# A change to a kernel

A Trainium2 kernel in raw Bass. Each change is traced through the code before it is run; then its result is given, and at the end why.

## The inputs

From the reference program:

~~~python
kernel_name = 'mk_gnn_preln_d1_gnn_r8_646952'
_drawn_inputs = setup_inputs
def setup_inputs(seed: int=0):
    np.random.seed(seed)
    _w = jnp.asarray
    def _rec_inputs():
        import jax
        import jax.numpy as jnp
        _gk = jax.random.key(seed)
        x = -0.000202 + 1 * jax.random.normal(jax.random.fold_in(_gk, 1), (12500, 64), jnp.float32)
        src = jax.random.randint(jax.random.fold_in(_gk, 2), (200000,), 0, 12500, jnp.int32)
        dst = jax.random.randint(jax.random.fold_in(_gk, 3), (200000,), 0, 12500, jnp.int32)
        _o = jnp.argsort(dst, stable=True)
        src = src[_o]
        dst = dst[_o]
        edge_attr_64 = -8.16379e-05 + 0.999858 * jax.random.normal(jax.random.fold_in(_gk, 12), (200000, 64), jnp.float32)
        return (x, src, dst, edge_attr_64)
    x, src, dst, edge_attr_64 = _rec_inputs()
    def _L0_gnn_setup():
        import jax, jax.numpy as jnp
        import numpy as np
        N_NODES = 12500
        N_EDGES = 200000
        IN_SIZE = 64
        OUT_SIZE = 64
        N_HEADS = 2
        NEG_SLOPE = 0.2
        BN_EPS = 1e-05
        key = jax.random.key(seed)
        ks = jax.random.split(key, 8)
        atom = jax.random.normal(ks[0], (N_NODES, IN_SIZE), dtype=jnp.float32)
        bond = jax.random.normal(ks[1], (N_EDGES, IN_SIZE), dtype=jnp.float32)
        W = jax.random.normal(ks[2], (IN_SIZE, OUT_SIZE * N_HEADS), dtype=jnp.float32) * 0.1
        attn_l = jax.random.normal(ks[3], (N_HEADS, OUT_SIZE), dtype=jnp.float32) * 0.1
        attn_r = jax.random.normal(ks[4], (N_HEADS, OUT_SIZE), dtype=jnp.float32) * 0.1
        bn_gamma = jnp.ones((OUT_SIZE,), dtype=jnp.float32)
        bn_beta = jnp.zeros((OUT_SIZE,), dtype=jnp.float32)
        src = jax.random.randint(ks[5], (N_EDGES,), 0, N_NODES, dtype=jnp.int32)
        dst = jax.random.randint(ks[6], (N_EDGES,), 0, N_NODES, dtype=jnp.int32)
        return {'atom': atom, 'bond': bond, 'W': W, 'attn_l': attn_l, 'attn_r': attn_r, 'bn_gamma': bn_gamma, 'bn_beta': bn_beta, 'src': src, 'dst': dst}
    _L0_gnn_all = _L0_gnn_setup()
    _L0_gnn_in = {k: v for k, v in _L0_gnn_all.items() if k in ('W', 'attn_l', 'attn_r', 'bn_gamma', 'bn_beta')}
    del _L0_gnn_all
    return {'x': x, 'src': src, 'dst': dst, 'edge_attr_64': edge_attr_64, 'L0_gnn_W': _L0_gnn_in['W'], 'L0_gnn_attn_l': _L0_gnn_in['attn_l'], 'L0_gnn_attn_r': _L0_gnn_in['attn_r'], 'L0_gnn_bn_gamma': _L0_gnn_in['bn_gamma'], 'L0_gnn_bn_beta': _L0_gnn_in['bn_beta']}
def setup_inputs(seed=0):
    import zlib
    import numpy as np
    out = dict(_drawn_inputs(seed))
    spreads = {'L0_gnn_bn_gamma': (1.0, 0.2), 'L0_gnn_bn_beta': (0.0, 0.1)}
    factors = {}
    for name, (base, spread) in spreads.items():
        noise = np.random.default_rng([zlib.crc32(name.encode()), seed]).standard_normal(out[name].shape)
        drawn = base * np.exp(spread * noise) if base else spread * noise
        out[name] = jnp.asarray(drawn.astype(out[name].dtype))
    for name, factor in factors.items():
        out[name] = (out[name] * factor).astype(out[name].dtype)
    return out
~~~

## The kernel

This version passes the check below. Parts that the changes do not touch are left out, as marked.

~~~python
import concourse.bass as bass
from concourse import mybir
from contextlib import ExitStack
N, E, F, H = 12500, 200000, 64, 2
P = 128
EPP = 2
GROUP = P * EPP
WIN = 32
CG = 16
CT = CG * EPP
NQ = 4
GQ, TQ = CG // NQ, CT // NQ
RAW = 2
# ... lines 14 to 16 left out
NCH = -(-E // CHUNK)
NGR = -(-E // GROUP)
NGP = NCH * CG
RP = 112
RG = NGP // RP
assert RP * RG == NGP
# ... lines 23 to 25 left out
FH = F + H
# ... lines 27 to 29 left out
EPAD = NGP * GROUP
# ... lines 31 to 36 left out
BIG = 1.0e37
NEG_SLOPE, LN_EPS, BN_EPS = 0.2, 1e-5, 1e-5
# ... lines 39 to 57 left out
COL_BUFS = 4
# ... lines 59 to 85 left out
def gnn_kernel(nc, x, src, dst, ea, w_l, gb_l, src_l, src_q, src_c, dst_l, dst_pad, dst_n, dst_r, base_l, base_q, base_o, ea_t, out):
    f32, i32, u8 = mybir.dt.float32, mybir.dt.int32, mybir.dt.uint8
    ALU, ACT, AX = mybir.AluOpType, mybir.ActivationFunctionType, mybir.AxisListType
    def view(ap, dims, off=0):
        return bass.AP(ap.tensor, ap.offset + off, [list(ap.ap[0])] + [list(d) for d in dims])
    with ExitStack() as ctx:
        def sb(name, shape, dt=f32):
            return ctx.enter_context(nc.sbuf_tensor(name, shape, dt))
        def sem(name):
            return ctx.enter_context(nc.semaphore(name))
        h_tab = nc.dram_tensor("h_tab", (N, FH), f32, kind="Internal").ap()
# ... lines 97 to 101 left out
        GS, ES, BS = CT * FH, CT * F1, CG // 2 * GROUP
        XR = GS + ES + BS
        work = sb("work", [P, XR + NZ * NR * F])
        assert XR <= NZ * NR * F and (NCH - 1) % 2 == 0 and EPP * NH == N
        gat = [view(work[:, :], [[CG * FH, EPP], [FH, CG], [1, FH]], i * XR) for i in range(2)]
# ... lines 107 to 111 left out
        HALF = F // H
# ... lines 113 to 126 left out
        elh = sb("elh", [P, 2, EPP, H, CG])
        offs = sb("offs", [P, P], i32)
        coffs, coffs_t, coffs_u = (sb(n, [P, EPP * P], i32) for n in ("coffs", "coffs_t", "coffs_u"))
        row_tile = sb("row_tile", [P, ROW_BUFS, FH])
        cols = sb("cols", [P, COL_BUFS, H, P])
        col_w = sb("col_w", [P, H, H, CG])
        raw_mv = sb("raw_mv", [P, 2, EPP, CG])
        ident = sb("ident", [P, P])
        ones = sb("ones", [P, P])
        iota_i = sb("iota_i", [P, WIN], i32)
        part_i = sb("part_i", [P, 1], i32)
        part = sb("part", [P, 1])
        zero1 = sb("zero1", [P, 1])
        wlr = sb("wlr", [P, 2 * H])
        wlr2 = sb("wlr2", [P, EPP * 2 * H])
        wpair = sb("wpair", [P, CG // 2, H, CG])
        wb = sb("wb", [P, H, F])
        flag = sb("flag", [P, 1], i32)[BP:BP + 1]
        flag_n = sb("flag_n", [P, 2])[BP:BP + 1]
# ... lines 146 to 165 stand in the diff
        carry = sb("carry", [R2, 2, R2])
        cin, cout = (carry[0:1, i, :].rearrange("p (h g) -> p h g", h=H) for i in range(2))
        cc = sb("cc", [R2, 2, R2])
        fmax = sb("fmax", [1, H, 1])
        fdif = sb("fdif", [1, H])
        fexp = sb("fexp", [1, H])
        rden = sb("rden", [P, NR, H])
        zw = sb("zw", [P, NR, H, F])
        zn = sb("zn", [P, 2, NR, F])
        stats = sb("stats", [P, NZ * BN6 + 3])
        raw_stats = sb("raw_stats", [P, 2])
        pre = stats[:, PRE * BN6:PRE * BN6 + 3]
        fold = sb("fold", [P, 2, P])
        eps1 = sb("eps1", [P, 1])
        col = sb("col", [P, 9])
        BOTH, MU, AVG, DEV, VAR, STD, SCALE, SHIFT = (slice(a, b) for a, b in ((0, 2), (2, 3), (3, 4), (4, 5), (5, 6), (6, 7),
                                                                              (7, 8), (8, 9)))
        xln = view(accf, [[F, NB], [1, F]])
        tln = view(accf, [[F, NB], [1, F]], NB * F)
        GW = GROUP + 1
        hrow = view(accf, [[FH, NB], [1, FH]], 2 * NB * F)
        o = 2 * NB * F + NB * FH
# ... lines 188 to 209 left out
        base_b, base_4 = lend(NGP).bitcast(i32), lend(NCH, NB4).bitcast(i32)
# ... lines 211 to 229 left out
        g_dstf, g_dup, g_h, g_ea, g_er = piece(1), piece(1), piece(FH), piece(F), piece(H)
# ... lines 231 to 234 left out
        p_s = ctx.enter_context(nc.psum_tensor("p_s", [P, 512], f32))
        p_m = ctx.enter_context(nc.psum_tensor("p_m", [P, 512], f32))
        p_r = ctx.enter_context(nc.psum_tensor("p_r", [P, 512], f32))
        p_q = ctx.enter_context(nc.psum_tensor("p_q", [P, 512], f32))
        po = [ctx.enter_context(nc.psum_tensor(f"po{i}", [P, 512], f32)) for i in range(2)]
        sT_ps = p_s[0:R2, 0:GROUP]
# ... lines 241 to 244 left out
        sL = p_r[0:R2, 0:GROUP]
        drow = p_r[0:R2, 0:GROUP + 2]
        mx_ps = p_r[0:R2, GROUP:2 * GROUP]
# ... lines 248 to 268 left out
        gat_in = [[sem(f"gat_in{q}_{k}") for k in range(NQ)] for q in range(2)]
# ... lines 270 to 316 left out
        elh_ok = sem("elh_ok")
        scores_made = sem("scores_made")
        scores_ok = sem("scores_ok")
# ... lines 320 to 369 left out
        def base_regs(c, g0, g1, which=mybir.EngineType.DVE):
            return list(nc.values_load_multi_w_load_instructions(
                bases[0:1, c * CG + g0:c * CG + g1], engines=[which], min_val=0, max_val=N,
# ... lines 373 to 378 left out
            return [(g, min(g + 4, groups_in(c))) for g in range(0, groups_in(c), 4)]
        def sum_home(c, g):
            if c < NCH - 1:
                return po[g // 8], (g % 8) * H * WIN
            return (po[0], po[1], pt[1], p_s)[g // 4], (g % 4) * H * WIN
        SUMS = 2 * (NCH - 1) + len(sums_of(NCH - 1))
        def tiles_of(c, k):
            return [(j, g) for g in range(k * GQ, (k + 1) * GQ) for j in range(EPP)
                    if (c * CG + g) * GROUP + j * P < E
                    and (j, g) not in row_tiles(c) + col_tiles(c)]
        def far_regs(c, o0, o1):
            return nc.values_load_multi_w_load_instructions(
                offs[c:c + 1, o0:o1], engines=[mybir.EngineType.SP], min_val=0, max_val=(N - 1) * FH * 4,
                skip_runtime_bounds_check_because="src and dst hold numbers of nodes")[1]
        col_batches = [(c, j, r0) for c in range(NCH) for j, g in col_tiles(c) for r0 in range(0, P, COL_BATCH)]
        assert len(col_batches) <= COL_ROUND * (NCH - COL_FIRST)
        def col_regs(c, o0, o1, which):
            return nc.values_load_multi_w_load_instructions(
# ... lines 397 to 402 stand in the diff
            eng.wait_ge(flag_ok, 1)
            r = nc.values_load(flag, engines=[which], min_val=0, max_val=1)
            return eng.If(r != 0)
        def z_bank(b):
            return {NZ - 4: po[0], NZ - 3: pt[0], NZ - 1: po[0]}.get(b, p_q)
        assert z_upto(NCH - 2) == NZ - 4
        def z_turned(b):
            return z_bank(b)[:, NR * H * F1:NR * H * F1 + NP_]
        def z_seen(c):
            return list(range(z_upto(c - 2), z_upto(c - 1)))
        HT = [(i, min(i + 4, NB // EPP)) for i in range(0, NB // EPP, 4)]
        HT_OF = [[n for n, (i, _) in enumerate(HT) if b0 <= i * EPP < b1] for b0, b1 in QS]
        assert all(EPP * HT[n][1] <= b1 for ns, (_, b1) in zip(HT_OF, QS) for n in ns)
        def hT(n):
            if n % 4 < 2:
                return view(onehot[:, :, :], [[NP_, 4], [1, NP_]], (n % 2) * 4 * P)
            return view(cols[:, :, :, :], [[NP_, 4], [1, NP_]], (n % 2) * 4 * P)
# ... lines 420 to 425 left out
        def _(sp):
            sp.dma_start(srcI[:, 0:RAW], src_l[:, 0:RAW]).then_inc(src0_in, 16)
            sp.dma_start(srcI[:, RAW:NCH], src_l[:, RAW:NCH]).then_inc(src_in, 16)
            sp.dma_start(drw_i[0:RP], bass.AP(dst_pad.tensor, 1, [[GROUP, RP], [RP * GROUP, RG], [1, GW]])).then_inc(drw_in, 16)
            def load_bond(c):
                if c >= 2:
                    sp.wait_ge(bond_turned, NQ * (c - 1))
# ... lines 433 to 443 left out
            sp.dma_start(base_b, bass.AP(base_l.tensor, 0, [[0, P], [1, NGP]])).then_inc(base_in, 16)
# ... lines 445 to 468 left out
            def load_rows(c, part):
                b0 = sum(BATCHES) * (c - ROW_FIRST + 1) + part * BATCHES[0]
                for n, r0 in batches[b0:b0 + BATCHES[part]]:
                    if n >= ROW_BUFS:
                        sp.wait_ge(e_ok, NQ * (ROW_CHUNKS[n - ROW_BUFS] + 1))
                    for p, r in enumerate(far_regs(ROW_CHUNKS[n], r0, r0 + BATCH), r0):
                        sp.dma_start(row_tile[p:p + 1, n % ROW_BUFS, :].bitcast(u8),
                                     h_bytes[bass.ds(r, FH * 4)].rearrange("(o f) -> o f", o=1)
# ... lines 477 to 479 left out
            sp.wait_ge(ertab_in, 48)
            for i in range(4):
                sp.wait_ge(hT_out[i], 32 * len(HT[i::4]))
            for i in range(H):
                sp.dma_start(hT_cols[:, i, :], hT_tab[i * HALF:(i + 1) * HALF, :]).then_inc(cols_table_in, 16)
            sp.wait_ge(offs_ok, 1)
            sp.wait_ge(htab_in, 32)
            for c in range(1, NCH):
                if c >= ROW_FIRST - 1:
                    sp.wait_ge(sums_made, 2 * (c - 1))
                    load_rows(c, 0)
                load_dst(c)
                if c + 1 < NCH:
                    load_bond(c + 1)
                if c >= ROW_FIRST - 1:
                    sp.wait_ge(p_turned, c)
                    load_rows(c, 1)
# ... lines 497 to 503 stand in the diff
            with if_flag(sp, ENG.SP):
                sp.wait_ge(q_init, 1)
                sp.dma_start(state_tab.rearrange("(p b) c -> p b c", p=GT), view(g_init, [[0, N // GT], [1, SROW]])
                             ).then_inc(q_cleared, 16)
                with sp.Fori(0, E // GT) as i:
                    sp.wait_ge(q_free, i + 1)
                    for t, sm, a in ((g_src, q_src, src), (g_dst, q_dst, dst)):
                        sp.dma_start(t, a[bass.ds(i * GT, GT)].rearrange("(p o) -> p o", o=1)).then_inc(sm, 16)
                    row = dst[bass.ds(i * GT, GT)]
                    sp.dma_start(g_row_i, row.rearrange("(o e) -> o e", o=1).broadcast_to([GT, GT])).then_inc(q_row, 16)
                    sp.dma_start(g_ea, ea[bass.ds(i * GT, GT), :]).then_inc(q_ea, 16)
                sp.wait_ge(q_free, E // GT + 1)
                with sp.Fori(0, N // GT) as b:
                    sp.wait_ge(q_state_turned, b + 1)
                    sp.dma_start(g_old, state_tab[bass.ds(b * GT, GT), :]).then_inc(q_state_in, 16)
            for i, (b0, b1) in enumerate(OUT):
                sp.wait_ge(y_ok, 1 + [t1 for _, t1 in TURN].index(b1))
# ... lines 521 to 524 left out
        def _(pool):
            nc.gpsimd.iota(part_i[:, :], [[1, 1]], base=0, channel_multiplier=1).then_inc(const_ok, 1)
            nc.gpsimd.memset(ident[:, :], 0.0).then_inc(const_ok, 1)
            nc.gpsimd.iota(iota_i[:, :], [[1, WIN]], base=0, channel_multiplier=0).then_inc(const_ok, 1)
            pool.wait_ge(const_ok, 3)
            nc.gpsimd.affine_select(out=ident[:, :], in_=ident[:, :], compare_op=ALU.not_equal, fill=1.0, base=0,
# ... lines 531 to 536 left out
            def keep_step(c, at):
                if c >= LEAD:
                    keep_step_late(c, at)
                elif c == RAW + 2:
# ... lines 541 to 546 left out
                elif c == RAW + 1:
                    if at == 4:
                        pool.wait_ge(scores_made, c - 2)
# ... lines 550 to 555 left out
                elif c == RAW:
                    if at == 15:
                        pool.wait_ge(own_turned, 1)
                    elif at == 22:
                        pool.wait_ge(er_added, 1)
                    elif at == 28:
                        pool.wait_ge(e_ok, NQ * RAW)
                elif c == RAW - 1 and 3 <= at <= 24 and at % 3 == 0:
                    pool.wait_ge(hT_ok, len(HT) - (25 - at) // 2)
            def keep_step_late(c, at):
                last = c == NCH - 1
                if at == 1:
                    pool.wait_ge(sums_made, 2 * (c - 1))
                elif at == (13 if last else 17):
                    pool.wait_ge(p_turned, c - (c == LEAD or last))
                elif last and at == 22:
                    pool.wait_ge(sums_made, 2 * c)
            def gather(c, k):
# ... lines 574 to 579 stand in the diff
                    pool.indirect_dma_start(out=row, out_offset=None, in_=x if c < RAW else h_tab,
                                            in_offset=bass.IndirectOffsetOnAxis(ap=srcI[:, c, j, g:g + 1], axis=0)
                                            ).then_inc(gat_in[q][k], 16)
            pool.wait_ge(src0_in, 16)
            for k in range(NQ):
                gather(0, k)
            for k in range(NQ):
                gather(1, k)
            pool.wait_ge(er_idx_in, 16)
            pool.wait_ge(ertab_in, 48)
            er_runs = er_tab.rearrange("(n o) -> n o", o=1)
            for q in range(NOG):
                n = min(P, NGP - q * P)
                pool.indirect_dma_start(out=er_run[0:n, q].rearrange("p n h -> p (n h)"), out_offset=None, in_=er_runs,
                                        in_offset=bass.IndirectOffsetOnAxis(ap=er_idx[0:n, q:q + 1], axis=0)
                                        ).then_inc(own_in, 16)
            pool.wait_ge(src_in, 16)
            pool.wait_ge(htab_in, 32)
            for c in range(RAW, NCH):
                for k in range(NQ):
# ... lines 600 to 625 left out
        def _(act):
# ... lines 627 to 651 left out
            def raw_squares(c):
                act.wait_ge(raw_centred, c + 1)
                nc.scalar.activation(prod, gat[c][:, :, :, 0:F], ACT.Square).then_inc(raw_squared, 1)
# ... lines 655 to 695 left out
            def load_cols(c):
                b0 = COL_ROUND * (c - COL_FIRST + 2)
                for cc, j, r0 in col_batches[b0:b0 + COL_BATCHES[0]]:
                    n = cols_upto(cc - 1) + j
                    if n >= COL_BUFS:
                        act.wait_ge(cols_read, n - COL_BUFS + 1)
                    for i, r in enumerate(col_regs(cc, j * P + r0, j * P + r0 + COL_BATCH, ENG.Activation), r0):
                        copied = nc.scalar.activation(view(cols[0:HALF, n % COL_BUFS, 0, i:i + 1], [[P, H]]),
                                                      view(acc[CP:P, 0, bass.ds(r, 1)], [[NACC, H]]), ACT.Copy)
                    copied.then_inc(cols_ok, 1)
# ... lines 706 to 759 left out
        def _(pe):
            mm = nc.tensor.matmul
            def z_block(b, made, kept):
# ... lines 763 to 765 left out
                for r in range(NR):
                    for hd in range(H):
                        c0 = (r * H + hd) * F1
                        m = mm(z_bank(b)[0:NP_, c0:c0 + F1], view(acc[0:F1, hd, 0:1], [[NR, NP_]], b * ZBL + r),
                               wz[:, hd, :], start=True, stop=True)
                m.then_inc(made, 1)
            def z_turn(b, read, turned):
                pe.wait_ge(read, b + 1)
                nc.tensor.transpose(z_turned(b), zn[0:NP_, b % 2].rearrange("p r f -> p (r f)"), ident[0:NP_, 0:NP_]
                                    ).then_inc(turned, 1)
            def er_table():
                for n, (i0, i1) in enumerate(HT):
# ... lines 778 to 780 left out
                    for i in range(i0, i1):
                        m = nc.tensor.transpose(ht_bank(n)[:, i - i0, :],
                                                xln[0:NP_, EPP * i:EPP * (i + 1), :].rearrange("p b f -> p (b f)"),
                                                ident[0:NP_, 0:NP_])
# ... lines 785 to 788 left out
            def er_of(n):
                pe.wait_ge(hT_ok, n + 1)
                for i in range(*HT[n]):
                    m = mm(p_s[0:NP_, i * EPP * 2 * H:(i + 1) * EPP * 2 * H], hT(n)[:, i - HT[n][0], :], wlr2[:, :],
# ... lines 793 to 796 left out
            for i in range(H):
                m = mm(wb_ps[:, i * F:(i + 1) * F], wB[:, i, :], ident[0:F, 0:F], start=True, stop=True)
            m.then_inc(wl_turned, 1)
            er_table()
            def turn(c, k):
                n = NQ * c + k
# ... lines 803 to 806 left out
                if k == NQ - 1 and col_tiles(c):
                    pe.wait_ge(cols_ok, col_batches_upto(c)[0])
                    pe.wait_ge(cols_dve_ok, col_batches_upto(c)[1])
                for j in range(EPP):
                    for i in range(2):
                        at = (j * 2 + i) * P
                        m = nc.tensor.transpose(pt[n % 2][:, at:at + P], bt[c % 2][:, 2 * k + i, j * P:(j + 1) * P], ident[:, :])
                        if (j, GQ * k + 2 * i) in col_tiles(c):
                            for h in range(H):
                                m = mm(pt[n % 2][:, at + h * HALF:at + (h + 1) * HALF],
                                       cols[0:HALF, (cols_upto(c - 1) + j) % COL_BUFS, h, :], ident[0:HALF, 0:HALF],
                                       start=False, stop=True, skip_group_check=True)
                m.then_inc(bond_turned, 1)
            def bond_scores(c):
                if c:
                    pe.wait_ge(scores_ok, c)
                for i in range(CG // 2):
                    m = mm(sT_ps, wpair[:, i, :, :].rearrange("p h g -> p (h g)"), bt[c % 2][:, i, :],
                           start=(i == 0), stop=False, skip_group_check=True)
                m.then_inc(bond_scored, 1)
            def col_scores(c):
                for j, g in col_tiles(c):
                    for i in range(H):
                        m = mm(sT_ps[:, j * P:(j + 1) * P], col_w[0:HALF, i, :, :].rearrange("p h g -> p (h g)"),
                               cols[0:HALF, (cols_upto(c - 1) + j) % COL_BUFS, i, :], start=False, stop=False,
                               skip_group_check=True)
                    m.then_inc(cols_read, 1)
            def own_turn():
                pe.wait_ge(own_in, 16 * NOG)
                for q in range(NOG):
                    n, cs = min(P, NGP - q * P), min(OC, NCH - q * OC)
                    for a in range(CG // NB4):
                        for hd in range(H):
                            c0 = q * OWC + hd * OC * NB4
                            m = mm(po[0][a * WIN:(a + 1) * WIN, c0:c0 + cs * NB4], er_run[0:n, q, :, hd],
                                   view(ident[0:n, :], [[CG, cs], [1, NB4]], a * NB4), start=True, stop=True)
                m.then_inc(own_turned, 1)
            def near_scores(c):
                pe.wait_ge(near_ok, c + 1)
                for b in range(NB4):
                    m = mm(sT_ps, er_st[:, b, :, :].rearrange("p h g -> p (h g)"), ohT[:, b, :], start=False, stop=False,
# ... lines 848 to 856 stand in the diff
            turn(0, 0)
            turn(0, 1)
            pe.wait_ge(er_ok, 1)
            bond_scores(0)
            turn(0, 2)
            turn(0, 3)
            pe.wait_ge(odd_ok, 1)
            mm(odd_ps, ones[0:RP, :], odd_n[0:RP, 0:1], start=True, stop=True).then_inc(odd_sum, 1)
            turn(1, 0)
            turn(1, 1)
            own_turn()
            near_scores(0)
            turn(1, 2)
            turn(1, 3)
            def chunk(c):
                new_z = range(z_upto(c - 1), z_upto(c)) if c >= LAG else range(0)
                if c == NCH - 1:
                    pe.wait_ge(sums_added, 2 * c)
# ... lines 875 to 879 left out
                if c == NCH - 1:
                    pe.wait_ge(e_ok, NQ * c + NQ - 1)
                    z_block(NZ - 3, z_made, zT_ok)
                    z_block(NZ - 2, z_made, zT_ok)
                if RAW <= c + 1 < NCH:
# ... lines 885 to 888 left out
                mm(fb_ps, ones[0:1, 0:F1], fexp[:, :], start=True, stop=True).then_inc(open_all, 1)
                pe.wait_ge(p_ok, c + 1)
                for j in range(EPP):
                    m = nc.tensor.transpose(p_e[:, :, j, :], pT[:, j * P:(j + 1) * P], ident[0:R2, 0:R2])
                m.then_inc(p_turned, 1)
                if RAW <= c + 1 < NCH:
# ... lines 895 to 902 left out
                pe.wait_ge(e_ok, NQ * (c + 1))
                for i, (g0, g1) in enumerate(sums_of(c)):
                    if g0 == 0 or c == NCH - 1:
                        pe.wait_ge(scaled_ok, c + 1 + i)
                    if c and g0 % 8 == 0:
                        pe.wait_ge(sums_added, 2 * (c - 1) + g0 // 8 + 1)
                    for g in range(g0, g1):
                        bank, w0 = sum_home(c, g)
                        for j in range(EPP):
                            m = mm(bank[0:F1, w0:w0 + H * WIN], edge[c % 2][:, j, g, :],
# ... lines 913 to 915 left out
                if c + 1 < NCH:
                    if c + 1 < RAW:
                        bond_scores(c + 1)
                    near_scores(c + 1)
                if RAW <= c + 1 < NCH:
# ... lines 921 to 935 left out
            with if_flag(pe, ENG.PE):
                closing()
                with pe.Fori(0, E // GT) as i:
                    pe.wait_ge(q_diag, i + 1)
                    mm(p_s[0:GT, 0:H * GT], ones[0:GT, 0:GT], g_diag.rearrange("p h e -> p (h e)"),
                       start=True, stop=True).then_inc(q_scores, 1)
                    pe.wait_ge(q_terms, i + 1)
                    mm(p_m[0:GT, 0:H * F1], g_same, g_u.rearrange("p h f -> p (h f)"),
                       start=True, stop=True).then_inc(q_sum, 1)
                pe.sem_inc(q_state_turned, 1)
                with pe.Fori(0, N // GT) as b:
                    pe.wait_ge(q_state_in, b * 16 + 16)
                    pe.wait_ge(q_state_ok, b + 1)
                    for hd in range(H):
                        m = mm(p_r[0:F1, hd * GT:(hd + 1) * GT], g_old[:, H + hd * F1:H + (hd + 1) * F1],
                               ident[0:GT, 0:GT], start=True, stop=True)
# ... lines 952 to 959 left out
            mm(p_s[:, 0:2], fold[:, 0, :], col[:, BOTH], start=True, stop=True)
            mm(p_s[:, 2:3], fold[:, 1, :], col[:, 0:1], start=True, stop=True).then_inc(bn_sum, 1)
            for n, (b0, b1) in enumerate(TURN):
# ... lines 963 to 965 left out
                for b in range(b0, b1):
                    m = nc.tensor.transpose(out_banks[n % len(out_banks)][0:NP_, (b - b0) * NR * F:(b - b0 + 1) * NR * F],
                                            view(accf, [[NZ, NP_]], b), ident[:, :])
                m.then_inc(z_back, 1)
        @block.vector
        def _(dve):
            v = nc.vector
            done = [v_steps, 0]
            def step(ins):
                done[1] += 1
                ins.then_inc(done[0], 1)
                dve.wait_ge(done[0], done[1])
            def also(ins):
                done[1] += 1
                ins.then_inc(done[0], 1)
# ... lines 981 to 990 left out
            step(v.memset(ends[:, :, :], 0.0))
            step(v.memset(carry[:, :, :], 0.0))
# ... lines 993 to 997 left out
            step(v.memset(tail_in[:, :, 0:1], -BIG))
            step(v.memset(head_in[:, :, CG:CG + 1], -BIG))
            for q in range(2):
                step(v.memset(edge[q][:, :, :, F:F1], 1.0))
            def rows_of(c, k):
                q, g0, g1 = c % 2, GQ * k, GQ * (k + 1)
                if k < NQ - 1 or not row_tiles(c):
                    return [(gat[q][:, :, g0:g1, :], slice(0, EPP), g0, g1)]
                n = ROW_CHUNKS.index(c) % ROW_BUFS
                if c == NCH - 1:
                    g = row_tiles(c)[0][1]
                    return [(gat[q][:, :, g0:g, :], slice(0, EPP), g0, g),
                            (row_tile[:, n:n + 1, :].unsqueeze(2), slice(0, 1), g, g + 1)]
                return [(gat[q][:, 0:1, g0:g1, :], slice(0, 1), g0, g1),
                        (gat[q][:, 1:2, g0:g1 - 1, :], slice(1, 2), g0, g1 - 1),
                        (row_tile[:, n:n + 1, :].unsqueeze(2), slice(1, 2), g1 - 1, g1)]
            def make_e(c, k):
                q = c % 2
                dve.wait_ge(gat_in[q][k], 16 * gathers_upto(c, k))
# ... lines 1017 to 1025 stand in the diff
                    added = v.tensor_tensor(edge[q][:, js, g0:g1, 0:F], rows_h[:, :, :, 0:F],
                                            turned[:, js, g0 - GQ * k:g1 - GQ * k, :], ALU.add)
                added.then_inc(e_ok, 1)
                fresh = [jg for jg in col_tiles(c + 2) if jg not in col_tiles(c)] if k == NQ - 1 and c + 2 < NCH else []
                if fresh:
                    dve.wait_ge(e_ok, NQ * (c + 1))
                    dve.wait_ge(elh_ok, NQ * (c + 1))
                    for j, g in fresh:
                        step(v.memset(gat[q][:, j, g, :], 0.0))
            per_row = [[CG, EPP], [1, CG], [0, F]]
            def centred(c):
                h = gat[c][:, :, :, 0:F]
                for k in range(NQ):
                    dve.wait_ge(gat_in[c][k], 16 * gathers_upto(c, k))
                step(v.tensor_reduce(g_mean, h, AX.X, ALU.add))
                step(v.tensor_scalar(far_m, g_mean, 1.0 / F, None, ALU.mult))
                step(v.tensor_tensor(h, h, view(far_m, per_row), ALU.subtract))
                signal(raw_centred)
            def normalised(c):
                h = gat[c][:, :, :, 0:F]
                dve.wait_ge(raw_squared, c + 1)
                step(v.tensor_reduce(g_var, prod, AX.X, ALU.add))
                step(v.tensor_scalar(g_var, g_var, 1.0 / F, LN_EPS, ALU.mult, ALU.add))
# ... lines 1049 to 1052 left out
            def scored(c):
                h = gat[c][:, :, :, 0:F]
                for hd in range(H):
                    step(v.tensor_tensor(prod, h, view(wb_ps[:, hd * F:(hd + 1) * F], [[0, EPP], [0, CG], [1, F]]),
                                         ALU.mult))
                    step(v.tensor_reduce(gat[c][:, :, :, F + hd], prod, AX.X, ALU.add))
            def centre(i):
                b0, b1 = QS[i]
                dve.wait_ge(x_in[i], 32)
                step(v.tensor_reduce(ln_a[0:NP_, b0:b1], xln[0:NP_, b0:b1], AX.X, ALU.add))
# ... lines 1063 to 1066 left out
            def variance(i):
                b0, b1 = QS[i]
                dve.wait_ge(ln_squared, i + 1)
                step(v.tensor_reduce(ln_a[0:NP_, b0:b1], xln[0:NP_, b0:b1], AX.X, ALU.add))
                step(v.tensor_scalar(ln_a[0:NP_, b0:b1], ln_a[0:NP_, b0:b1], 1.0 / F, LN_EPS, ALU.mult, ALU.add))
# ... lines 1072 to 1082 left out
            for i, ab in enumerate((alb, arb)):
                step(v.tensor_tensor(wtmp[:, :], Wd[:, :], ab[:, :], ALU.mult))
                step(v.tensor_reduce(wlr[:, i * H:(i + 1) * H], wtmp[:, :].rearrange("p (h d) -> p h d", h=H), AX.X, ALU.add))
# ... lines 1086 to 1112 left out
            for a in range(CG // NB4):
                w = slice(a * WIN, (a + 1) * WIN)
                step(v.tensor_scalar(tgt[w], base_4[w].rearrange("p c b -> p (c b)"), part[w], float(-a * WIN),
                                     ALU.add, ALU.add))
            dve.wait_ge(drw_in, 16)
            step(v.tensor_tensor(odd, drw_i[0:RP, :, 1:GW], drw_i[0:RP, :, 0:GROUP], ALU.is_lt))
            step(v.tensor_reduce(odd_n[0:RP, 0:1], odd, AX.XY, ALU.add))
            step(v.tensor_tensor(wide[0:RP], drw_i[0:RP, :, GROUP - 1], drw_i[0:RP, :, 0], ALU.subtract))
            step(v.tensor_scalar(wide[0:RP], wide[0:RP], float(WIN), None, ALU.is_ge))
            step(v.tensor_reduce(odd_n[0:RP, 1:2], wide[0:RP], AX.X, ALU.add))
            step(v.tensor_tensor(odd_n[0:RP, 0:1], odd_n[0:RP, 0:1], odd_n[0:RP, 1:2], ALU.add))
# ... lines 1124 to 1128 left out
            step(v.tensor_copy(hrow[0:NP_, :, F:FH], view(p_s[0:NP_, :], [[2 * H, NB], [1, H]])))
            signal(er_ok)
            scored(0)
            for k in range(NQ):
# ... lines 1133 to 1135 left out
            def penalties(c):
                dve.wait_ge(drow_in, 16 * (c + 1))
                step(v.tensor_copy(drow, drow_i[:, :]))
                v.tensor_tensor(pen[:, :], drow_i[:, 1:GROUP + 2], drow[:, 0:GROUP + 1], ALU.not_equal).then_inc(drow_free, 1)
                own = drow[:, 1:GROUP + 1]
                also(v.tensor_scalar(pen_first[:, :], own, drow[:, 1:2], -BIG, ALU.not_equal, ALU.mult))
                also(v.tensor_scalar(pen_last[:, :], own, drow[:, GROUP:GROUP + 1], -BIG, ALU.not_equal, ALU.mult))
                also(v.tensor_scalar(ends[:, LINKF, 0:1], drow[:, GROUP:GROUP + 1], drow[:, 0:1], -BIG,
                                     ALU.not_equal, ALU.mult))
                step(v.tensor_scalar(ends[:, LINKB, 0:1], drow[:, 1:2], drow[:, GROUP + 1:GROUP + 2], -BIG,
                                     ALU.not_equal, ALU.mult))
                dve.wait_ge(drow_free, c + 1)
                step(v.tensor_scalar(pen[:, :], pen[:, :], -BIG, None, ALU.mult))
                step(v.tensor_copy(view(ends[:, CONNF, :], [[(CONNB - CONNF) * R2, 2], [1, 1]]), view(pen[:, :], [[GROUP, 2], [1, 1]])))
# ... lines 1150 to 1152 left out
            def make_near(c):
                dve.wait_ge(near_in, 16 * (c + 1))
                also(v.tensor_tensor(ohT, ohT_i[:, :, :], view(tgt[:, c * NB4:(c + 1) * NB4], [[1, NB4], [0, GROUP]]),
# ... lines 1156 to 1159 left out
            step(v.tensor_scalar(offs[0:NCH, :], offs[0:NCH, :], float(FH * 4), None, ALU.mult))
# ... lines 1161 to 1184 left out
            for k in range(NQ):
                make_e(1, k)
            dve.wait_ge(ident_ok, 1)
            step(v.tensor_tensor(fold[:, 0, :].rearrange("p (r f) -> p r f", r=NR), view(ident[:, :], [[0, NR], [1, F]]),
                                 view(ident[:, :], [[0, NR], [1, F]], F), ALU.add))
            step(v.tensor_scalar(fold[:, 0, :], fold[:, 0, :], 1.0 / NR, None, ALU.mult))
            step(v.tensor_tensor(fold[:, 1, :], ident[:, :], fold[:, 0, :], ALU.subtract))
# ... lines 1192 to 1195 left out
            step(v.scalar_tensor_tensor(node, t, -float(NB), node, ALU.mult, ALU.add))
            step(v.tensor_scalar(u, node, 0.0, None, ALU.is_lt))
            step(v.tensor_tensor(t, t, u, ALU.subtract))
            step(v.scalar_tensor_tensor(node, u, float(NB), node, ALU.mult, ALU.add))
            step(v.tensor_scalar(u, node, 1, None, ALU.bitwise_and))
            step(v.tensor_scalar(node, node, 1, None, ALU.logical_shift_right))
            step(v.scalar_tensor_tensor(t, node, float(NP_), t, ALU.mult, ALU.add))
            step(v.scalar_tensor_tensor(node, u, float(NH), t, ALU.mult, ALU.add))
            signal(coffs_ok)
            def z_block(b, made, read, turned):
# ... lines 1206 to 1214 left out
                v.tensor_tensor(zb, n[:, :, 0, :], n[:, :, 1, :], ALU.add).then_inc(read, 1)
            def z_stat(b, kept):
                dve.wait_ge(kept, b + 1)
                at = b * BN6 + (3 if b >= PRE else 0)
                also(v.bn_stats(stats[:, at:at + BN6], zT[:, b, :]))
            def z_stat_halves(b):
                dve.wait_ge(zT_ok, b + 1)
                at = b * BN6 + (3 if b >= PRE else 0)
                for r in range(NR):
                    also(v.bn_stats(stats[r * F:(r + 1) * F, at:at + BN6], acc[0:F, r, b * NP_:(b + 1) * NP_]))
            def pre_stats():
                dve.wait_ge(done[0], done[1])
                step(v.bn_aggr(raw_stats[:, :], stats[:, 0:PRE * BN6]))
                also(v.tensor_copy(pre[:, 1:2], raw_stats[:, 0:1]))
                also(v.tensor_scalar(pre[:, 2:3], raw_stats[:, 1:2], float(PRE * NP_), None, ALU.mult))
            last_base = []
            def load_cols(c, i):
# ... lines 1232 to 1234 left out
                for cc, j, r0 in col_batches[b0:b0 + 1]:
                    n = cols_upto(cc - 1) + j
                    if n >= COL_BUFS:
                        dve.wait_ge(cols_read, n - COL_BUFS + 1)
                    for i, r in enumerate(col_regs(cc, j * P + r0, j * P + r0 + COL_BATCH, ENG.DVE), r0):
                        copied = v.tensor_copy(view(cols[0:HALF, n % COL_BUFS, 0, i:i + 1], [[P, H]]),
                                               view(acc[CP:P, 0, bass.ds(r, 1)], [[NACC, H]]))
                    copied.then_inc(cols_dve_ok, 1)
            def chunk(c):
                last = c == NCH - 1
                if last:
                    base = last_base
                    z_block(NZ - 4, z_made, z_ok, zT_made)
                    make_e(c, NQ - 2)
                    make_e(c, NQ - 1)
                else:
                    if c >= RAW:
                        make_e(c, NQ - 1)
                    for b in z_seen(c):
                        z_block(b, z_made, z_ok, zT_made)
# ... lines 1255 to 1268 stand in the diff
                for hd in range(H):
                    also(v.tensor_tensor_scan(tail_in[:, hd, 1:CG + 1], rw(LINKF, hd), rw(TAILC, hd),
                                              tail_in[:, hd, 0:1], ALU.add, ALU.max))
                    (step if hd else also)(v.tensor_tensor_scan(view(head_in[:, hd, :], [[-1, CG]], CG - 1),
                                              view(rw(LINKB, hd), [[-1, CG]], CG - 1),
                                              view(rw(HEADC, hd), [[-1, CG]], CG - 1), -BIG, ALU.add, ALU.max))
                also(v.tensor_tensor(cin, tail_in[:, :, 0:CG],
                                     rows[0:1, CONNF, :].rearrange("p (h g) -> p h g", h=H), ALU.add))
                step(v.tensor_tensor(cout, head_in[:, :, 1:CG + 1],
                                     rows[0:1, CONNB, :].rearrange("p (h g) -> p h g", h=H), ALU.add))
                step(v.tensor_tensor(fmax[:, :, :], cin[:, :, 0:1], head_in[:, :, 0:1], ALU.max))
# ... lines 1280 to 1287 stand in the diff
                    z_block(NZ - 3, z_made, z_ok, zT_made)
                else:
                    also(v.tensor_copy(tail_in[:, :, 0:1], tail_in[:, :, CG:CG + 1]))
                    base += base_regs(c, 4, 8)
                if RAW <= c + 1 < NCH:
                    make_e(c + 1, 0)
                if last:
                    z_stat(NZ - 5, zT_ok)
                dve.wait_ge(p_turned, c + 1)
                if c:
                    dve.wait_ge(sums_made, 2 * c)
                if last:
                    for g0, g1 in sums_of(c):
                        for j in range(EPP):
                            t0, n = j * CG + g0, g1 - g0
                            part_ok = v.tensor_tensor(scaled[:, t0:t0 + n, :, :], view(onehot[:, t0:t0 + n, :], [[WIN, n], [0, H], [1, WIN]]),
                                                      view(p_m[:, t0:t0 + 1], [[1, n], [CT, H], [0, WIN]]), ALU.mult)
                        part_ok.then_inc(scaled_ok, 1)
# ... lines 1306 to 1319 left out
                if RAW <= c + 1 < NCH - 1:
# ... lines 1321 to 1329 left out
                also(v.tensor_tensor(at, at, fb_ps.unsqueeze(2), ALU.mult))
                for i, (g0, g1) in enumerate(sums_of(c)):
                    dve.wait_ge(sums_made, 2 * c + i + 1)
                    for g in range(g0, g1):
                        at = acc[0:F1, :, bass.ds(base[g], WIN)]
                        bank, w0 = sum_home(c, g)
                        added = v.tensor_tensor(at, at, bank[0:F1, w0:w0 + H * WIN].rearrange("p (h w) -> p h w", h=H),
                                                ALU.add)
                        if i and g == g0:
# ... lines 1339 to 1341 left out
                        if g + 1 < g1:
                            also(added)
# ... lines 1344 to 1347 left out
                    if g1 == 8 and RAW <= c + 1 < NCH:
# ... lines 1349 to 1364 left out
            with if_flag(dve, ENG.DVE):
# ... lines 1366 to 1368 left out
                run(v.memset(g_init[:, 0:H], -BIG))
# ... lines 1370 to 1372 left out
                with dve.Fori(0, E // GT) as i:
# ... lines 1374 to 1378 left out
                    run(v.tensor_scalar(g_apart, g_row, g_dstf, -BIG, ALU.not_equal, ALU.mult))
# ... lines 1380 to 1382 left out
                    run(v.scalar_tensor_tensor(g_to, g_dup, float(N), g_dstf, ALU.mult, ALU.add))
                    dve.wait_ge(q_h, i * 16 + 16)
                    dve.wait_ge(q_ea, i * 16 + 16)
                    run(v.tensor_tensor(g_e[:, 0:F], g_h[:, 0:F], g_ea, ALU.add))
                    for hd in range(H):
                        run(v.tensor_tensor(g_prod, g_e[:, 0:F], wb[0:GT, hd, :], ALU.mult))
                        run(v.tensor_reduce(g_s[:, hd:hd + 1], g_prod, AX.X, ALU.add))
                    dve.wait_ge(q_er, i * 16 + 16)
                    run(v.tensor_tensor(g_s, g_s, g_er, ALU.add))
                    run(v.scalar_tensor_tensor(g_s, g_s, NEG_SLOPE, g_s, ALU.mult, ALU.max))
                    for hd in range(H):
                        run(v.tensor_scalar(g_diag[:, hd, :], ident[0:GT, 0:GT], g_s[:, hd:hd + 1], None, ALU.mult))
                    signal(q_diag)
                    dve.wait_ge(q_scores, i + 1)
                    run(v.tensor_tensor(g_sb, p_s[0:GT, 0:H * GT].rearrange("p (h e) -> p h e", h=H),
                                        view(g_apart, [[0, H], [1, GT]]), ALU.add))
# ... lines 1399 to 1410 left out
                    for hd in range(H):
                        c0 = H + hd * F1
                        run(v.scalar_tensor_tensor(g_new[:, c0:c0 + F1], g_old[:, c0:c0 + F1], g_ex[:, H + hd:H + hd + 1],
                                                   p_m[0:GT, hd * F1:(hd + 1) * F1], ALU.mult, ALU.add))
# ... lines 1415 to 1439 left out
            v.scalar_tensor_tensor(col[:, VAR], col[:, DEV], col[:, DEV], col[:, AVG], ALU.mult, ALU.add).then_inc(bn_step, 1)
# ... lines 1441 to 1444 left out
            v.scalar_tensor_tensor(col[:, SHIFT], col[:, SCALE], col[:, MU], gb[:, 1:2], ALU.mult, ALU.add).then_inc(bn_ok, 1)
            dve.wait_ge(xres_in, 32)
            for n, (b0, b1) in enumerate(TURN):
                dve.wait_ge(z_back, n + 1)
                v.scalar_tensor_tensor(xres[0:NP_, b0:b1], view(out_banks[n % len(out_banks)][0:NP_, :],
                                                                [[NR * F, b1 - b0], [1, NR * F]]), 0.0,
                                       xres[0:NP_, b0:b1], ALU.max, ALU.add).then_inc(y_ok, 1)
_INS = ["x", "src", "dst", "edge_attr_64"]
def kernel(**inputs):
# ... lines 1454 to 1483 left out
    base_p[:NGP] = lay["base_l"]
# ... lines 1485 to 1496 left out
~~~

## The check

Each version is built for the chip and then run in the instruction-level simulator with its race detector on. The run must end, and the outputs must be finite and agree with the reference within bounds. A version can fail by a data race, a semaphore race, a deadlock, NaN or inf, wrong values, a read of memory that it has not written, or a refusal by the build. The simulator fills memory that was never written with NaN and refuses most reads of bytes that still belong to an earlier tile. The race detector takes semaphore waits and drains, with what follows from them, as order. Queue order serves between TensorE's matmuls and transposes, except in the row-tile case below; on another engine it does not order a compute instruction's write after an earlier compute instruction's read, whatever the distance. It also counts as data races, when nothing orders them, two engines on one PSUM bank and 32-partition quadrant, reads included; two matmuls from different row tiles of one tiling mode into one bank and quadrant; and two Pool instructions in which different Q7 cores both read or both write the same 16 partitions, the cores being counted from each operand's start partition. A wait on an engine's compute instruction covers its earlier compute instructions. Most reads of SBUF or PSUM bytes last written under another tensor's name are refused, padding included.

## Change 1, to the kernel above

~~~diff
--- before.py
+++ after.py
@@ -146,20 +146,22 @@
         wz = sb("wz", [F1, H, F1])
         gb = sb("gb", [P, 2])
         R2 = H * CG
-        s_low = sb("s_low", [R2, GROUP])
         sdif = sb("sdif", [R2, GROUP])
         pT = sb("pT", [R2, GROUP])
         drow_i = sb("drow_i", [R2, GROUP + 2], i32)
         pen = sb("pen", [R2, GROUP + 1])
         pen_first = sb("pen_first", [R2, GROUP])
         pen_last = sb("pen_last", [R2, GROUP])
-        lanes = sb("lanes", [P, max(3 * GROUP, NGP)])
-        scans = lanes[0:R2, 0:2 * GROUP]
-        fw, bw = scans[:, 0:GROUP], scans[:, GROUP:2 * GROUP]
-        mx = lanes[0:R2, 2 * GROUP:3 * GROUP]
+        TAILC, CONNF, LINKF, CONNB, LINKB, HEADC = range(6)
+        ENDS0 = GROUP
+        HEAD0 = ENDS0 + HEADC * R2
+        MX0 = HEAD0 + GROUP
+        lanes = sb("lanes", [P, max(MX0 + GROUP, NGP)])
+        fw = lanes[0:R2, ENDS0 - GROUP + 1:ENDS0 + 1]
+        bw = lanes[0:R2, HEAD0:HEAD0 + GROUP]
+        mx = lanes[0:R2, MX0:MX0 + GROUP]
+        ends = lanes[0:R2, ENDS0:ENDS0 + 6 * R2].rearrange("p (i r) -> p i r", i=6)
         bases = lanes[BP:BP + 1, 0:NGP].bitcast(i32)
-        TAILC, HEADC, CONNF, LINKF, CONNB, LINKB = range(6)
-        ends = sb("ends", [R2, 6, R2])
         rows = sb("rows", [R2, 6, R2])
         tail_in = sb("tail_in", [1, H, CG + 1])
         head_in = sb("head_in", [1, H, CG + 1])
@@ -397,6 +399,8 @@
                 coffs[c:c + 1, o0:o1], engines=[which], min_val=0, max_val=N - 1,
                 skip_runtime_bounds_check_because="src and dst hold numbers of nodes")[1]
         h_bytes = h_tab.rearrange("n f -> (n f)").bitcast(u8)
+        def scores_copied(c):
+            return c < RAW or c == NCH - 1
         def gathers_upto(c, k):
             return sum(len(tiles_of(i, k)) for i in range(c % 2, c + 1, 2))
         def if_flag(eng, which):
@@ -497,7 +501,7 @@
             sp.wait_ge(zT_ok, Z_IN)
             sp.dma_start(zT[F:P, 0:Z_IN, :], view(acc[0:F, 1, :], [[NP_, Z_IN], [1, NP_]])).then_inc(z_packed, 16)
             sp.wait_ge(sums_made, 2 * (NCH - 1))
-            sp.wait_ge(elh_ok, NQ * NCH)
+            sp.wait_ge(elh_ok, NQ * (RAW + 1))
             for p0, p1 in zip(PS, PS[1:]):
                 sp.dma_start(xres[p0:p1], x.rearrange("(p b r) f -> p b (r f)", p=NP_, r=NR)[p0:p1]).then_inc(xres_in, 16)
             sp.wait_ge(sums_added, SUMS)
@@ -574,6 +578,7 @@
                 q = c % 2
                 if c >= 2:
                     pool.wait_ge(e_ok, NQ * (c - 2) + k + 1)
+                    pool.wait_ge(scores_made, c - 1)
                 for n, (j, g) in enumerate(tiles_of(c, k), EPP * GQ * k):
                     keep_step(c, n)
                     row = gat[q][:, j, g, 0:F] if c < RAW else gat[q][:, j, g, :]
@@ -848,9 +853,16 @@
                            skip_group_check=True)
                 m.then_inc(er_added, 1)
             def far_scores(c):
-                pe.wait_ge(elh_ok, NQ * (c + 1))
+                q = c % 2
+                if scores_copied(c):
+                    pe.wait_ge(elh_ok, NQ * (RAW + 1 if c == NCH - 1 else c + 1))
+                else:
+                    for k in range(NQ):
+                        pe.wait_ge(gat_in[q][k], 16 * gathers_upto(c, k))
                 for j in range(EPP):
-                    m = mm(sT_ps[:, j * P:(j + 1) * P], elh[:, c % 2, j, :, :].rearrange("p h g -> p (h g)"), ident[:, :],
+                    row_scores = (elh[:, q, j, :, :] if scores_copied(c)
+                                  else gat[q][:, j, :, F:FH].rearrange("p g h -> p h g"))
+                    m = mm(sT_ps[:, j * P:(j + 1) * P], row_scores, ident[:, :],
                            start=False, stop=True, skip_group_check=True)
                 m.then_inc(scores_made, 1)
             pe.wait_ge(hT_ok, len(HT))
@@ -1017,9 +1029,11 @@
                 if k == NQ - 1 and row_tiles(c):
                     n = ROW_CHUNKS.index(c)
                     dve.wait_ge(rows_in[n % ROW_BUFS], 16 * rows_due(n))
-                for rows_h, js, g0, g1 in rows_of(c, k):
-                    copied = v.tensor_copy(elh[:, q, js, :, g0:g1], rows_h[:, :, :, F:FH].rearrange("p j g h -> p j h g"))
-                copied.then_inc(elh_ok, 1)
+                if scores_copied(c):
+                    for rows_h, js, g0, g1 in rows_of(c, k):
+                        copied = v.tensor_copy(elh[:, q, js, :, g0:g1],
+                                               rows_h[:, :, :, F:FH].rearrange("p j g h -> p j h g"))
+                    copied.then_inc(elh_ok, 1)
                 dve.wait_ge(bond_turned, NQ * c + k + 1)
                 turned = pt[k % 2][:, :].rearrange("p (j g f) -> p j g f", j=EPP, g=GQ)
                 for rows_h, js, g0, g1 in rows_of(c, k):
@@ -1255,14 +1269,11 @@
                     make_onehot(c)
                     base = base_regs(c, 0, 4)
                 dve.wait_ge(scores_made, c + 1)
-                step(v.tensor_scalar(s_low[:, :], sT_ps, NEG_SLOPE, None, ALU.mult))
-                v.tensor_tensor(sL, sT_ps, s_low[:, :], ALU.max).then_inc(scores_ok, 1)
+                v.scalar_tensor_tensor(sL, sT_ps, NEG_SLOPE, sT_ps, ALU.mult, ALU.max).then_inc(scores_ok, 1)
                 dve.wait_ge(scores_ok, c + 1)
-                also(v.tensor_tensor_scan(fw, pen[:, 0:GROUP], sL, -BIG, ALU.add, ALU.max))
+                step(v.tensor_tensor_scan(fw, pen[:, 0:GROUP], sL, -BIG, ALU.add, ALU.max))
                 step(v.tensor_tensor_scan(view(bw, [[-1, GROUP]], GROUP - 1), view(pen[:, :], [[-1, GROUP]], GROUP),
-                                          view(sL, [[-1, GROUP]], GROUP - 1), -BIG, ALU.add, ALU.max))
-                step(v.tensor_copy(view(ends[:, TAILC, :], [[(HEADC - TAILC) * R2, 2], [1, 1]]),
-                                   view(scans[:, :], [[1, 2], [1, 1]], GROUP - 1)))
+                                          view(fw, [[-1, GROUP]], GROUP - 1), -BIG, ALU.add, ALU.max))
                 step(v.transpose(rows[:, :, :].rearrange("p i r -> p (i r)"), ends[:, :, :].rearrange("p i r -> p (i r)")))
                 def rw(i, hd):
                     return rows[0:1, i, hd * CG:(hd + 1) * CG]
@@ -1280,8 +1291,7 @@
                 step(v.tensor_tensor(fdif[:, :], cin[:, :, 0], fmax[:, :, 0], ALU.subtract))
                 signal(open_diff)
                 also(v.transpose(cc[:, :, :].rearrange("p i r -> p (i r)"), carry[:, :, :].rearrange("p i r -> p (i r)")))
-                step(v.tensor_tensor(mx_ps, fw, bw, ALU.max))
-                step(v.scalar_tensor_tensor(mx_ps, pen_first[:, :], cc[:, 0, 0:1], mx_ps, ALU.add, ALU.max))
+                step(v.scalar_tensor_tensor(mx_ps, pen_first[:, :], cc[:, 0, 0:1], bw, ALU.add, ALU.max))
                 step(v.scalar_tensor_tensor(mx[:, :], pen_last[:, :], cc[:, 1, 0:1], mx_ps, ALU.add, ALU.max))
                 v.tensor_tensor(sdif[:, :], sL, mx[:, :], ALU.subtract).then_inc(diff_ok, 1)
                 if last:
~~~

### Trace

1. The hunks in order.
 - Allocation: `s_low` and the separate `ends` go. `fw`, `bw` and `mx` move within `lanes`, and `ends` becomes a window of it. The six row indices are renumbered.
 - New `scores_copied(c)`: true for c < 2 and for c = NCH-1.
 - SP: the wait before `xres` becomes `elh_ok` >= `NQ * (RAW + 1)`.
 - Pool: `gather` adds `scores_made` >= c-1 for c >= 2.
 - PE: `far_scores` reads `gat` for middle chunks, after `gat_in`, and `elh` otherwise.
 - DVE `make_e`: the copy to `elh` and its `elh_ok` increment happen only where `scores_copied(c)`.
 - DVE `chunk`: a fused leaky step, a backward scan over `fw`, the ends copy removed, the max over `fw` and `bw` removed.

2. Layout. R2 = 32, GROUP = 256, NCH = 49, NGP = 784. ENDS0 = 256, HEAD0 = 256 + 5*32 = 416, MX0 = 672, width max(928, 784) = 928. `fw` is columns 1 to 256, `ends` 256 to 447, `bw` 416 to 671, `mx` 672 to 927. The last element of `fw` is column 256, which is `ends[:, TAILC, 0]`. The first of `bw` is 416, which is `ends[:, HEADC, 0]`. `lanes` grows 576 bytes per partition while `s_low` (1024) and `ends` (768) go, so space shrinks.

3. Does the transpose read anything unwritten or wrong? It takes columns 256 to 447. `v.memset(ends[:, :, :], 0.0)` wrote all of them under the name `lanes`. Only partition 0 of `rows` is used, so only column 0 of each 32-column block matters; the `bw` values at 417 to 447 land in other rows. `penalties` writes through `(CONNB - CONNF) * R2`, which is 64 in both numberings. `bases` sits on partition BP; its value is left out, but its columns already overlapped the old `scans`, which the passing kernel rewrites in every chunk, so BP must lie outside partitions 0 to 31 and nothing is shared. This closes.

4. Is the backward scan over `fw` still right? `fw[i]` is the running maximum of the segment up to i. Scanning it backwards with the same penalties gives the maximum of the whole segment within the group at every i. So `bw` replaces the old maximum of `fw` and `bw`, and `bw[0]` is still the first segment's maximum. The forward scan is now a `step`, so `fw` has landed before it is read. Both SBUF inputs start at partition 0. It closes.

5. The fused `v.scalar_tensor_tensor(sL, sT_ps, NEG_SLOPE, sT_ps, ...)` takes two tensor inputs from PSUM. The Trainium skill's PSUM page says a VectorE instruction may take one; given two, the chip reads the second as zeros, with no error. The removed pair kept `s_low` in SBUF and so had one. On the chip the result would be max(0.2*s, 0). Whether the build refuses this or the simulator models it cannot be read from the code. It stays as a real fault with an open form (H or F).

6. Pool's new wait. For c = 2 it needs `scores_made` >= 1, which is `far_scores(0)`; for c = 48 it needs 47, which is `far_scores(46)`. That call needs only the gathers of chunk 46 and earlier work, so no cycle forms here, and a gather into `gat[q]` follows PE's reads of the same slot. It closes.

7. Which data does `far_scores(c)` now read in a middle chunk? `tiles_of` leaves out `row_tiles(c) + col_tiles(c)`. Column tiles of `gat` are zeroed by the `fresh` memset and get their scores in `col_scores`. Row tiles are different: `load_rows` writes `row_tile[p:p+1, n % ROW_BUFS, :]`, and `rows_of` takes tile (1, 15) from `row_tile` for a row chunk other than the last. The old code copied `row_tile[..., F:FH]` into `elh`. In such a chunk the new `gat[q][:, j, :, F:FH]` at j = 1, g = 15 would hold the score of an older chunk's sources, since nothing printed writes that slot for c. The branch for non-last chunks, and the ring test `n >= ROW_BUFS`, allow for such chunks, but the definition of `row_tiles` is left out, so whether any exists is open. In each one, 128 edges would get the left score of other nodes. That would be finite and wrong, and it would show in the output if the run ends.

8. Every wait on `elh_ok`. Increments are now 4 in chunk 0, 4 in chunk 1, none in chunks 2 to 47, and 4 in chunk 48; the total is 12.
 - SP waits for 12: reachable.
 - `far_scores(0)` waits for 4 and `far_scores(1)` for 8: reachable. `far_scores(48)` waits for 12: reachable once `make_e(48, 3)` has run.
 - `make_e`, under `if fresh`, still has `dve.wait_ge(elh_ok, NQ * (c + 1))`. The diff does not alter it.

9. Can that last wait be met? For c = 0 it needs 4 and for c = 1 it needs 8, both reached. For c = 2 it needs 12, while the value is 8 until `make_e(48, ...)`, which is on the same DVE queue behind the wait. For c = 10 it needs 44, which is above the final total. So any `fresh` at c >= 2 stops DVE for good, and with it `e_ok`, `scores_ok`, PE and Pool.

10. Is `fresh` non-empty at some c >= 2? It is non-empty where `col_tiles(c + 2)` has a tile that `col_tiles(c)` lacks. The two buffers alternate, so the first column chunk of each parity triggers it. With the first column chunk at COL_FIRST, and COL_FIRST below NCH, the first triggers are c = COL_FIRST-2 and, if the next chunk has column tiles too, COL_FIRST-1. Where later chunks have column tiles, avoiding c >= 2 needs them in chunks 2 and 3 already, and no growth later; with no column tiles at all nothing triggers. A start at 3 triggers c = 2 for chunk 4; a start at 4 or more, but below NCH, triggers c >= 2 directly. The definitions of `col_tiles` and COL_FIRST are left out, so this is not settled beyond doubt. The separate name beside RAW and the general test `jg not in col_tiles(c)` point to a later start.

11. Were that wait somehow passed, the memset would have another problem. PE's `far_scores(c)` now reads the same slot of `gat`, and neither `e_ok` nor `elh_ok` covers that PE read. For c >= 2 DVE reaches the memset in `make_e(c, 3)` before its wait on `scores_made` >= c+1. This is the same place, behind the wait of step 9.

12. Does PE see the zeros of a column tile? `bond_scores(c+2)` waits `scores_ok` >= c+2, which DVE raises in chunk c+1, after the stepped memset of chunk c. This closes.

13. The operand `gat[q][:, j, :, F:FH].rearrange("p g h -> p h g")` is a stationary operand of 2 x 16 = 32 columns on 128 partitions. That matches 32 output partitions, and dim 0 alone carries partitions. It looks legal.

14. Weighing. The scan rewrite and the layout hold. Three possible faults remain. The unreduced `elh_ok` wait in the `fresh` branch, if `fresh` is non-empty at some c >= 2, ends the run before any output can be compared. If it is not reached, stale row-tile scores would give wrong values, provided a middle chunk has a row tile. The double PSUM read may be refused or may also give wrong values. The forecast is a hang: DVE waits for an `elh_ok` count that its own skipped copies would have supplied.

Verdict before the run: it deadlocks (chance of passing: 5 in 100).

### Result

The version was refused by the build.

~~~text
AssertionError: matmul: the stationary operand (lhsT) lowers to [[12640, 128], [1, 2], [66, 16]], which must be a [K, M] pattern with exactly one free dimension (got 3 dims including the partition dim); slice or rearrange lhsT so its free dims merge (the compiler back end: "RHS AP can only have one free dimension")
  line 764, in gnn_kernel: @block.tensor
  line 947, in _: chunk(c)
  line 889, in chunk: far_scores(c)
  line 865, in far_scores: m = mm(sT_ps[:, j * P:(j + 1) * P], row_scores, ident[:, :],
~~~

## Trying a fix

The message refuses the operand that step 13 passed. Its pattern has 128 partitions of step 12640, then the free dims [1, 2] and [66, 16]: `F:FH` picks 2 heads, and 16 tiles stand FH = 66 apart. The head step of 1 cannot merge with the tile step of 66 in either order. The line `else gat[q][:, j, :, F:FH].rearrange("p g h -> p h g")` set this off; `elh` is packed, so its 32 columns merge. One matmul per head would have to start its output at partition 16, inside a row group of 32. The repair must supply packed scores in every chunk, so the copy stays, and with it the original counts on `elh_ok`. That also removes the doubts of steps 7 to 11: whatever row tiles a chunk has, their scores come from `row_tile`. Pool's added wait then guards nothing. Step 5's double PSUM read is mended too, with `bw` as scratch. The layout and the scan rewrite stay.

~~~diff
--- before.py
+++ after.py
@@ -400,6 +400,4 @@
                 skip_runtime_bounds_check_because="src and dst hold numbers of nodes")[1]
         h_bytes = h_tab.rearrange("n f -> (n f)").bitcast(u8)
-        def scores_copied(c):
-            return c < RAW or c == NCH - 1
         def gathers_upto(c, k):
             return sum(len(tiles_of(i, k)) for i in range(c % 2, c + 1, 2))
@@ -502,5 +500,5 @@
             sp.dma_start(zT[F:P, 0:Z_IN, :], view(acc[0:F, 1, :], [[NP_, Z_IN], [1, NP_]])).then_inc(z_packed, 16)
             sp.wait_ge(sums_made, 2 * (NCH - 1))
-            sp.wait_ge(elh_ok, NQ * (RAW + 1))
+            sp.wait_ge(elh_ok, NQ * NCH)
             for p0, p1 in zip(PS, PS[1:]):
                 sp.dma_start(xres[p0:p1], x.rearrange("(p b r) f -> p b (r f)", p=NP_, r=NR)[p0:p1]).then_inc(xres_in, 16)
@@ -579,5 +577,4 @@
                 if c >= 2:
                     pool.wait_ge(e_ok, NQ * (c - 2) + k + 1)
-                    pool.wait_ge(scores_made, c - 1)
                 for n, (j, g) in enumerate(tiles_of(c, k), EPP * GQ * k):
                     keep_step(c, n)
@@ -854,14 +851,7 @@
                 m.then_inc(er_added, 1)
             def far_scores(c):
-                q = c % 2
-                if scores_copied(c):
-                    pe.wait_ge(elh_ok, NQ * (RAW + 1 if c == NCH - 1 else c + 1))
-                else:
-                    for k in range(NQ):
-                        pe.wait_ge(gat_in[q][k], 16 * gathers_upto(c, k))
+                pe.wait_ge(elh_ok, NQ * (c + 1))
                 for j in range(EPP):
-                    row_scores = (elh[:, q, j, :, :] if scores_copied(c)
-                                  else gat[q][:, j, :, F:FH].rearrange("p g h -> p h g"))
-                    m = mm(sT_ps[:, j * P:(j + 1) * P], row_scores, ident[:, :],
+                    m = mm(sT_ps[:, j * P:(j + 1) * P], elh[:, c % 2, j, :, :].rearrange("p h g -> p (h g)"), ident[:, :],
                            start=False, stop=True, skip_group_check=True)
                 m.then_inc(scores_made, 1)
@@ -1030,9 +1020,7 @@
                     n = ROW_CHUNKS.index(c)
                     dve.wait_ge(rows_in[n % ROW_BUFS], 16 * rows_due(n))
-                if scores_copied(c):
-                    for rows_h, js, g0, g1 in rows_of(c, k):
-                        copied = v.tensor_copy(elh[:, q, js, :, g0:g1],
-                                               rows_h[:, :, :, F:FH].rearrange("p j g h -> p j h g"))
-                    copied.then_inc(elh_ok, 1)
+                for rows_h, js, g0, g1 in rows_of(c, k):
+                    copied = v.tensor_copy(elh[:, q, js, :, g0:g1], rows_h[:, :, :, F:FH].rearrange("p j g h -> p j h g"))
+                copied.then_inc(elh_ok, 1)
                 dve.wait_ge(bond_turned, NQ * c + k + 1)
                 turned = pt[k % 2][:, :].rearrange("p (j g f) -> p j g f", j=EPP, g=GQ)
@@ -1270,5 +1258,6 @@
                     base = base_regs(c, 0, 4)
                 dve.wait_ge(scores_made, c + 1)
-                v.scalar_tensor_tensor(sL, sT_ps, NEG_SLOPE, sT_ps, ALU.mult, ALU.max).then_inc(scores_ok, 1)
+                step(v.tensor_scalar(bw, sT_ps, NEG_SLOPE, None, ALU.mult))
+                v.tensor_tensor(sL, sT_ps, bw, ALU.max).then_inc(scores_ok, 1)
                 dve.wait_ge(scores_ok, c + 1)
                 step(v.tensor_tensor_scan(fw, pen[:, 0:GROUP], sL, -BIG, ALU.add, ALU.max))
~~~

Scores reach PE as in the passing kernel, with 4 increments of `elh_ok` per chunk, so every wait on it can be met. `bw` is free until the backward scan, and the wait on `scores_ok` orders its read before that overwrite; its overlap with `ends` covers only the HEADC block, which the scan rewrites before the transpose. The remaining risk is a left-out line that uses `lanes`, `ends` or `scans` in another way. The new scan results should agree with the reference. Chance of passing: 86 in 100.

The patched version failed with a data race.

~~~text
RaceCondition: Single-core race (core 0)
READ(cc) without proper synchronization with prior op WRITE(cc) which is DVE instruction #167, but this READ is only synchronized with DVE instructions through #166.
Prior Instruction I-12018 : DVE StreamTranspose out=[dt.float32@cc_set:[[64, 32], [1, 64]]] in=[dt.float32@carry_set:[[64, 32], [1, 64]]]  update:S[v_steps]++1
Current Instruction I-12019 : DVE TensorScalarPtr out=[dt.float32@p_r_set+256:[[512, 32], [1, 256]]] in=[dt.float32@pen_first_set:[[256, 32], [1, 256]], dt.float32@cc_set:[[64, 32], [1, 1]], dt.float32@lanes_set+416:[[928, 32], [1, 256]]] op0=AluOpType.add reverse0=False op1=AluOpType.max reverse1=False apply_transpose=False is_tensor_scalar_addr=False is_scalar_tensor_tensor=True is_tensor_tensor_scan=False negate_second_output=False  update:S[v_steps]++1
~~~

### A second try, on top of the first

The refused operand of the first try is gone; a fault of change 1 that it hid now shows. Instruction 167 on DVE is the transpose into `cc`. It is issued through `also`, which raises `v_steps` and does not wait. The next instruction, I-12019, takes `cc[:, 0, 0:1]` as its scalar, while DVE has waited only through 166. Queue order does not order a read after a write on DVE. In the first kernel `step(v.tensor_tensor(mx_ps, fw, bw, ALU.max))` stood between the two; its wait on `v_steps` covered the transpose as well. Change 1 removed that line and so the wait. The repair must wait for the transpose before its first reader: issuing it through `step` does so and also covers `cc[:, 1, 0:1]`. The other printed places where the change removed a step are sound: both scans are now stepped before their results are read.

~~~diff
--- before.py
+++ after.py
@@ -1280,5 +1280,5 @@
                 step(v.tensor_tensor(fdif[:, :], cin[:, :, 0], fmax[:, :, 0], ALU.subtract))
                 signal(open_diff)
-                also(v.transpose(cc[:, :, :].rearrange("p i r -> p (i r)"), carry[:, :, :].rearrange("p i r -> p (i r)")))
+                step(v.transpose(cc[:, :, :].rearrange("p i r -> p (i r)"), carry[:, :, :].rearrange("p i r -> p (i r)")))
                 step(v.scalar_tensor_tensor(mx_ps, pen_first[:, :], cc[:, 0, 0:1], bw, ALU.add, ALU.max))
                 step(v.scalar_tensor_tensor(mx[:, :], pen_last[:, :], cc[:, 1, 0:1], mx_ps, ALU.add, ALU.max))
~~~

`step` gives the transpose the same increment of `v_steps` and adds a wait for it, so the counts of all later waits stay the same. DVE waits only for its own finished work, which cannot deadlock. Both `pen_first` and `pen_last` steps then read a landed `cc`. The race came in a chunk after the new scans and the `ends` transpose had run clean, which speaks for the layout; a left-out reader or the final values remain the risk. Chance of passing: 88 in 100.

The patched version passed the check.

The check confirms the patched version: packed scores in every chunk satisfy the build, and the stepped transpose ends the race on `cc`. It was not run on a chip. The patch cures both faults, and gives up the skipped copies, Pool's added wait and the fused leaky step. The swap of `sT_ps` for `bw` was never tested alone, so the runs do not show whether the check needs it; by the rule in step 5 the chip does. The first try's "inside a row group of 32" is wrong: an output's start partition selects the column group.

## Why change 1 failed

Two free dims of a stationary operand merge only if the outer step equals the inner step times its count. With g outside h the test is 66 against 1 * 2; with h outside g it is 1 against 66 * 16. Neither order passes.

The earlier operand, `elh[:, c % 2, j, :, :].rearrange("p h g -> p (h g)")`, passes: h steps 16 over 16 elements of g, so it is one run of 32. The copy in `make_e` supplied that packing, and change 1 skipped it for the middle chunks.

The second fault has its own rule, from the check: DVE may read what it wrote only after a wait or a drain that covers the write. An `also` gives no such wait; the next `step` does, for everything before it. The removed `step` on `mx_ps` was therefore also the wait for the transpose into `cc`, although it never touched `cc`.

On a chip. The build refuses this version, so no program exists and nothing reaches a chip.

The trace in hindsight. Step 13 went wrong. It counted "2 x 16 = 32 columns" and closed on "It looks legal". It checked the column count and that dim 0 alone carries partitions, but assumed that two free dims would serve as the stationary side.

Step 14's "The scan rewrite and the layout hold" also went too far. Step 1 listed "the max over `fw` and `bw` removed", and step 4 checked the values that replace it, but neither asked what its `step` had been waiting for. That was the race that the first try uncovered, and the first try missed it as well.

The forecast followed steps 8 to 10 instead. Their count of `elh_ok` (12 in all) is correct, but whether the wait in the `fresh` branch is ever emitted stays open in the print, and a refused build comes before any semaphore counts, so no hang could show. The possible stale row-tile scores of step 7 and the possible memset of step 11 were not run either. With `elh` filled in every chunk, the patched version has none of these three. Step 5's double PSUM read is gone from it too; no message names that read, so the runs do not show how the check treats it.

To carry over. When a change feeds a matmul's stationary operand straight from a strided buffer in place of a packed copy, write out the [step, count] pairs of its free dims and check that they merge into one, not only that the column count fits. When it removes an instruction that also waits, list the earlier writes and reads which that wait covered; for each write find the next reader or writer, and for each read the next writer, of the same bytes.
